# A change to a kernel

A Trainium2 kernel in raw Bass. Each change is traced through the code before it is run; then its result is given, and at the end why.

## The inputs

The reference program's inputs, by name, type and shape:

~~~text
L0_attn_x: float32 [1, 2048, 128]
L0_attn_W_in_o: float32 [128, 512]
L0_attn_b_in_o: float32 [512]
L0_attn_W_out_o: float32 [256, 128]
L0_attn_b_out_o: float32 [128]
L0_attn_W_in_i: float32 [256, 512]
L0_attn_conv_w: float32 [256, 4]
L0_attn_conv_b: float32 [256]
L0_attn_W_xp: float32 [256, 160]
L0_attn_W_dt: float32 [128, 256]
L0_attn_b_dt: float32 [256]
L0_attn_A_log: float32 [256, 16]
L0_attn_D_skip: float32 [256]
L0_attn_W_out_i: float32 [256, 256]
L0_ffn_ln1_w: float32 [128]
L0_ffn_ln1_b: float32 [128]
L0_ffn_q_w: float32 [128, 128]
L0_ffn_q_b: float32 [128]
L0_ffn_k_w: float32 [128, 128]
L0_ffn_k_b: float32 [128]
L0_ffn_v_w: float32 [128, 128]
L0_ffn_v_b: float32 [128]
L0_ffn_o_w: float32 [128, 128]
L0_ffn_o_b: float32 [128]
L0_ffn_ln2_w: float32 [128]
L0_ffn_ln2_b: float32 [128]
L0_ffn_router_w: float32 [128, 16]
L0_ffn_fc1_w: float32 [16, 128, 512]
L0_ffn_fc1_b: float32 [16, 512]
L0_ffn_fc2_w: float32 [16, 512, 128]
L0_ffn_fc2_b: float32 [16, 128]
L1_attn_Wq: float32 [128, 128]
L1_attn_Wk: float32 [128, 128]
L1_attn_Wv: float32 [128, 128]
L1_attn_Wo: float32 [128, 128]
L1_ffn_router_w: float32 [8, 128]
L1_ffn_experts_bias: float32 [8]
L1_ffn_w1: float32 [8, 128, 256]
L1_ffn_w3: float32 [8, 128, 256]
L1_ffn_w2: float32 [8, 256, 128]
L1_ffn_sw1: float32 [1, 128, 256]
L1_ffn_sw3: float32 [1, 128, 256]
L1_ffn_sw2: float32 [1, 256, 128]
~~~

## The kernel

This version passes the check below. Parts that the changes do not touch are left out, as marked.

~~~python
from contextlib import ExitStack
import concourse.bass as bass
from concourse import mybir
ALU = mybir.AluOpType
ACT = mybir.ActivationFunctionType
AX = mybir.AxisListType
F32 = mybir.dt.float32
BF16 = mybir.dt.bfloat16
I32 = mybir.dt.int32
P = 128
T = 2048
D = 128
NT = T // P
CW = 512
NC = T // CW
DI = 256
NM = DI // P
NS = 16
HALF = T // 2
EPS = 1e-5
# ... lines 21 to 30 left out
def program(nc, a, out):
    with ExitStack() as ctx:
        ctx.enter_context(nc.allow_non_contiguous_dma(reason="small per-channel vectors"))
        def sb(name, shape, dt=F32):
            return ctx.enter_context(nc.sbuf_tensor(name, shape, dt))
        def sem(name):
            return ctx.enter_context(nc.semaphore(name))
        arena = sb("arena", [P, 18, T])
        extra = sb("extra", [P, 4112])
        psum_a = ctx.enter_context(nc.psum_tensor("psum_a", [P, T], F32))
        psum_b = ctx.enter_context(nc.psum_tensor("psum_b", [P, T], F32))
        psum_ab = [psum_a, psum_b]
        def slot(i):
            return arena[:, i, :]
        def pair(i):
            return arena[:, i:i + 2, :]
        def tiled(ap):
            return ap.rearrange("p (t d) -> p t d", d=D)
        ident = sb("ident", [P, P])
        ident_bf = sb("ident_bf", [P, P], BF16)
        ones_row = sb("ones_row", [1, P])
        ones_bf = sb("ones_bf", [P, P], BF16)
        tri_bf = sb("tri_bf", [P, P], BF16)
        mask_q = sb("mask_q", [P, 2 * CW], BF16)
        mask_k = sb("mask_k", [P, P], BF16)
        select = sb("select", [96, 2 * NS, P], BF16)
        sum_groups = sb("sum_groups", [P, 32])
        w_in_o = sb("w_in_o", [P, 2 * DI])
        w_in_i = sb("w_in_i", [P, NM, 2 * DI])
# ... lines 60 to 65 stand in the diff
        conv_w = vec[:, 16:24].rearrange("p (m k) -> p m k", m=NM)
        q_b, k_b, q_b_scaled = vec[:, 24:25], vec[:, 25:26], vec[:, 26:27]
        a_neg = sb("a_neg", [P, NM, NS])
        rows = sb("rows", [P, 7, D])
        b_out_row, ln1_w, ln1_b, v_b_row, o_b_row, ln2_w, ln2_b = (rows[:, i, :] for i in range(7))
        w_att = [sb(f"w_att{i}", [P, 4, D]) for i in range(2)]
        w_raw = sb("w_raw", [P, 4, D])
        stats = sb("stats", [P, NT, 6])
# ... lines 74 to 88 stand in the diff
            return NC * (NORMS.index(name) + 1)
        def turn_normed(e, name, xn, filled):
            for c in range(NC):
                e.wait_ge(tile_normed, normed(name) - NC + c + 1)
                for t in range(4 * c, 4 * c + 4):
                    i = e.transpose(psum_a[:, t * P:(t + 1) * P], xn[:, t * P:(t + 1) * P], ident[:, :])
                i.then_inc(filled, 1)
        def read_turned(e, xT, filled, read):
            for c in range(NC):
                e.wait_ge(filled, c + 1)
                e.activation(xT[:, c * CW:(c + 1) * CW], psum_a[:, c * CW:(c + 1) * CW], ACT.Copy).then_inc(read, 1)
        counts = {"dve": 0, "act": 0, "pool": 0}
        def dve_link(e, ins):
            counts["dve"] += 1
            ins.then_inc(dve_step, 1)
            e.wait_ge(dve_step, counts["dve"])
        def act_link(e, ins):
            counts["act"] += 1
            ins.then_inc(act_step, 1)
            e.wait_ge(act_step, counts["act"])
        def pool_link(e, ins):
            counts["pool"] += 1
            ins.then_inc(pool_step, 1)
            e.wait_ge(pool_step, counts["pool"])
        def norm_dve(e, name, src, dst, affine=None):
            n = NORMS.index(name)
            with e.Fori(0, NC) as c:
                for k in range(4):
                    e.bn_stats(stats[:, bass.ds(4 * c + k, 1), :].rearrange("p a b -> p (a b)"),
                               src[:, ds(4 * c + k, D)]).then_inc(tile_stats, 1)
            e.wait_ge(tile_stats, NT * (n + 1))
            for t in range(NT):
                e.bn_aggr(meanvar[:, t, :], stats[:, t, :]).then_inc(tile_aggr, 1)
            e.wait_ge(tile_aggr, NT * (n + 1))
            e.tensor_scalar(spread[:, :], meanvar[:, :, 1], EPS, None, ALU.add).then_inc(var_ready, 1)
            e.wait_ge(std_ready, n + 1)
            e.reciprocal(spread[:, :], spread[:, :]).then_inc(rstd_ready, 1)
            e.wait_ge(rstd_ready, n + 1)
            for c in range(NC):
                for t in range(4 * c, 4 * c + 4):
                    i = e.tensor_scalar(dst[:, t * D:(t + 1) * D], src[:, t * D:(t + 1) * D], meanvar[:, t:t + 1, 0],
                                        spread[:, t:t + 1], ALU.subtract, ALU.mult)
                if affine is not None:
                    chunk = tiled(dst)[:, 4 * c:4 * c + 4, :]
                    for row, op in zip(affine, (ALU.mult, ALU.add)):
                        dve_link(e, i)
                        i = e.tensor_tensor(chunk, chunk, row.unsqueeze(1).to_broadcast([P, 4, D]), op)
                i.then_inc(tile_normed, 1)
            e.wait_ge(tile_normed, normed(name))
        def norm_act(e, name):
            e.wait_ge(var_ready, NORMS.index(name) + 1)
# ... lines 140 to 156 stand in the diff
        dBu = [arena[:, i, :].rearrange("p (m n) -> p m n", m=NM) for i in (4, 1)]
        NCB = 3
        c_rows = [extra[:, i * HALF:(i + 1) * HALF] for i in range(NCB)]
        hs = [arena[:, i, :].rearrange("p (m n) -> p m n", m=NM) for i in (15, 3)]
        hc = [[arena[:, 17, 0:HALF], arena[:, 17, HALF:T]], [arena[:, 16, HALF:T], extra[:, NCB * HALF:(NCB + 1) * HALF]]]
        STEPS = 2 * NS
        out_i = pair(7)
        x1 = slot(1)
# ... lines 165 to 178 stand in the diff
        c_loaded = [sem(f"c_loaded{i}") for i in range(NCB)]
        dA0_ready, dA1_ready = sem("dA0_ready"), sem("dA1_ready")
        dBu_done = sem("dBu_done")
        scan_done = sem("scan_done")
        hc0_done, hc1_done = sem("hc0_done"), sem("hc1_done")
        carry_saved = sem("carry_saved")
        y_added = sem("y_added")
# ... lines 186 to 196 stand in the diff
                (w_dt[:, :], a["L0_attn_W_dt"]),
                (b_dt, a["L0_attn_b_dt"].rearrange("(m p) -> p m", p=P)),
                (a_neg[:, :, :], a["L0_attn_A_log"].rearrange("(m p) n -> p m n", p=P)),
                (d_skip, a["L0_attn_D_skip"].rearrange("(m p) -> p m", p=P)),
                (w_out_i[:, :, :], a["L0_attn_W_out_i"].rearrange("(k p) n -> p k n", p=P)),
                (w_out_o[:, :, :], a["L0_attn_W_out_o"].rearrange("(k p) n -> p k n", p=P)),
                (b_out_row, row_of(a["L0_attn_b_out_o"])),
# ... lines 204 to 210 stand in the diff
            for i, (m, v) in enumerate([(ident[:, :], 0.0), (ident_bf[:, :], 0.0), (mask_q[:, :], 0.0),
                                        (tri_bf[:, :], 1.0), (mask_k[:, :], 0.0), (select[:, :, :], 0.0),
                                        (sum_groups[:, :], 0.0), (ones_bf[:, :], 1.0), (ones_row[:, :], 1.0)]):
                e.memset(m, v).then_inc(consts_zeroed, 1)
            e.wait_ge(consts_zeroed, 9)
            for m in (ident, ident_bf):
                e.affine_select(out=m[:, :], in_=m[:, :], compare_op=ALU.not_equal, fill=1.0, base=0,
                                pattern=[[-1, P]], channel_multiplier=1).then_inc(consts_ready, 1)
            e.affine_select(out=mask_q[:, 2 * CW - P:], in_=mask_q[:, 2 * CW - P:], compare_op=ALU.is_ge, fill=NEG, base=0,
                            pattern=[[-1, P]], channel_multiplier=1).then_inc(consts_ready, 1)
            e.affine_select(out=tri_bf[:, :], in_=tri_bf[:, :], compare_op=ALU.is_ge, fill=0.0, base=0,
                            pattern=[[1, P]], channel_multiplier=-1).then_inc(consts_ready, 1)
            e.affine_select(out=mask_k[:, :], in_=mask_k[:, :], compare_op=ALU.is_ge, fill=NEG, base=0,
                            pattern=[[1, P]], channel_multiplier=-1).then_inc(consts_ready, 1)
            for g in range(3):
                e.wait_ge(consts_ready, 5 + g)
                e.affine_select(out=select[32 * g:32 * g + 32, :, :], in_=select[32 * g:32 * g + 32, :, :],
                                compare_op=ALU.not_equal, fill=1.0, base=0,
                                pattern=[[-1, 2 * NS], [0, P]], channel_multiplier=1).then_inc(consts_ready, 1)
            for g in range(4):
                e.wait_ge(consts_ready, 8 + g)
                e.affine_select(out=sum_groups[32 * g:32 * g + 32, :], in_=sum_groups[32 * g:32 * g + 32, :],
                                compare_op=ALU.not_equal, fill=1.0, base=0,
                                pattern=[[-1, 32]], channel_multiplier=1).then_inc(consts_ready, 1)
# ... lines 235 to 243 stand in the diff
                for m in range(NM):
                    e.wait_ge(scan_done, 2 * step + m + 1)
                    if step >= 2:
# ... lines 247 to 256 stand in the diff
                h, n = step // NS, step % NS
# ... lines 258 to 298 stand in the diff
                    i = e.matmul(psum_a[:, c * CW:(c + 1) * CW], select[:, n, :],
                                 bc_parts[:, h * HALF + c * CW:h * HALF + (c + 1) * CW], start=True, stop=True)
                i.then_inc(b_spread, 1)
            def add_y(step):
                for m in range(NM):
                    e.wait_ge((hc0_done, hc1_done)[m], step + 1)
                    if step == NS:
                        e.wait_ge(yg_ready, 1)
                    for c in range(2):
                        i = e.matmul(psum_b[:, m * HALF + c * CW:m * HALF + (c + 1) * CW], ident[:, :], hc[step % 2][m][:, c * CW:(c + 1) * CW],
                                     start=(step % NS == 0), stop=(step % NS == NS - 1), skip_group_check=True)
                    i.then_inc(y_added, 1)
            spread_b(0)
            for step in range(STEPS):
                if step + 1 < STEPS:
                    spread_b(step + 1)
# ... lines 315 to 369 stand in the diff
            for step in range(STEPS):
                if step + 1 < STEPS:
                    if step:
                        e.wait_ge(scan_done, 2 * step)
                    decay(step + 1, 1, dA1[(step + 1) % 2], dA1_ready)
                    e.wait_ge(scan_done, 2 * step + 1)
                    decay(step + 1, 0, dA0, dA0_ready)
                if step < NS:
# ... lines 378 to 417 stand in the diff
                if step >= 2:
                    e.wait_ge(scan_done, 2 * step - 2)
                e.tensor_tensor(dBu[step % 2], du[:, :, h * HALF:(h + 1) * HALF], psum_a[:, 0:HALF].unsqueeze(1).to_broadcast([P, NM, HALF]),
                                ALU.mult).then_inc(dBu_done, 1)
            def gated(h):
                cols = slice(h * HALF, (h + 1) * HALF)
                e.wait_ge(y_added, (h + 1) * 2 * NS)
                for m in range(NM):
# ... lines 426 to 428 left out
                e.tensor_tensor(gate_in[:, :, cols], xc[:, :, cols], gate_in[:, :, cols], ALU.mult).then_inc(yg_ready, 1)
            e.wait_ge(c_stored, 16)
            weighted_input(0)
            for step in range(STEPS):
                h, n = step // NS, step % NS
                e.wait_ge(dBu_done, step + 1)
                for m in range(NM):
# ... lines 436 to 439 left out
                    if step >= 2:
                        e.wait_ge((hc0_done, hc1_done)[m], step - 1)
                        e.wait_ge(carry_saved, min(step - 1, NS))
                    start = 0.0 if h == 0 else carry[:, m, n:n + 1]
                    e.tensor_tensor_scan(hs[step % 2][:, m, :], (dA0, dA1[step % 2])[m], dBu[step % 2][:, m, :], start,
                                         ALU.mult, ALU.add).then_inc(scan_done, 1)
                if step + 1 < STEPS:
                    weighted_input(step + 1)
                if step == NS + 1:
                    gated(0)
# ... lines 450 to 460 stand in the diff
        for c in range(NC):
            for ks in ((0,), (1,), (2, 3)):
                SCORES.append((c, [(4 * c + k, k, CW - k * P, (k - ks[0]) * 2 * P) for k in ks], "diagonal", c))
# ... lines 464 to 480 left out
        def max_piece(*reads):
            at, products, taken = 0, [], []
            for i, c in reads:
                width = CW if c < i // 4 else tail(i)
# ... lines 485 to 541 left out
            return at if kind == "first" else at + (pair - 1) * LEN_RING["mid"]
        def phase(kind, b):
            return ring_start(kind, b) % NB
# ... lines 545 to 550 stand in the diff
            s = Attention()
            s.filled = sem(f"att{L}_filled")
            s.xT_read = sem(f"att{L}_xT_read")
            s.qkv_read = sem(f"att{L}_qkv_read")
            s.qk_split = sem(f"att{L}_qk_split")
            s.parts_stored = sem(f"att{L}_parts_stored")
            s.ring_filled = sem(f"att{L}_ring_filled")
            s.ring_freed = sem(f"att{L}_ring_freed")
            s.scores_filled = sem(f"att{L}_scores_filled")
            s.exp_done = sem(f"att{L}_exp_done")
            s.context_done = sem(f"att{L}_context_done")
            s.context_read = sem(f"att{L}_context_read")
            s.maxrow_split = sem(f"att{L}_maxrow_split")
            s.maxrow_turned = sem(f"att{L}_maxrow_turned")
            s.value_staged = sem(f"att{L}_value_staged")
            if wt_raw is not None:
                s.weights_turned, s.weights_read = sem(f"att{L}_weights_turned"), sem(f"att{L}_weights_read")
# ... lines 568 to 574 stand in the diff
            s.m_loaded = [sem(f"att{L}_m_loaded{b}") for b in range(2)]
            s.e_loaded = [sem(f"att{L}_e_loaded{b}") for b in range(2)]
            s.maxrow_loaded = [sem(f"att{L}_maxrow_loaded{b}") for b in range(2)]
            s.q_dram = nc.dram_tensor(f"q_parts{L}", [NH, 3, HD, T], BF16).ap()
            s.k_dram = nc.dram_tensor(f"k_parts{L}", [NH, 5, HD, T], BF16).ap()
            s.m_dram = nc.dram_tensor(f"max_rows{L}", [2, 3 * QT, P], BF16).ap()
            s.xn, s.xT = x_in, slot(3)
            s.q_parts = arena[:, 4:6, :].rearrange("p a n -> p (a n)").bitcast(BF16).rearrange("p (i n) -> p i n", i=4)
# ... lines 583 to 654 left out
        def att_pool(e, s):
# ... lines 656 to 663 left out
            def stage(h, b):
                e.tensor_copy(s.vs[:, b, :, ones_column(b) - HD:ones_column(b)], tiled(s.v)[:, :, bass.ds(h * HD, HD)]).then_inc(s.value_staged, 1)
            e.wait_ge(s.parts_stored, 8 * 16)
            e.memset(arena[:, 4:6, :], 0.0).then_inc(s.pool_set, 1)
# ... lines 668 to 693 left out
        def att_pe(e, s):
            if s.wt_raw is not None:
                e.wait_ge(tile_normed, normed(s.norm) - NC + 1)
# ... lines 697 to 716 left out
            def ring_piece(h, b, n, x):
                ps, kind, k = ring(n), x[0], x[1]
# ... lines 719 to 811 left out
        def att_act(e, s):
            if s.wt_raw is not None:
                e.wait_ge(s.weights_turned, 1)
                e.activation(s.w[:, :, :].rearrange("p a n -> p (a n)"), psum_b[:, 0:4 * P], ACT.Copy).then_inc(s.weights_read, 1)
            read_turned(e, s.xT, s.filled, s.xT_read)
            for n, (scale, bias) in enumerate(((SCORE_SCALE, q_b_scaled), (1.0, k_b))):
                e.wait_ge(s.filled, NC + n + 1)
                if s.L == 0:
                    e.activation(s.full[n], psum_ab[1 - n][:, :], ACT.Identity, scale=scale, bias=bias).then_inc(s.qkv_read, 1)
                else:
                    e.activation(s.full[n], psum_ab[1 - n][:, :], ACT.Copy, scale=scale).then_inc(s.qkv_read, 1)
            if s.L == 1:
                e.wait_ge(s.filled, NC + 3)
                e.activation(s.v, psum_b[:, :], ACT.Copy).then_inc(s.qkv_read, 1)
# ... lines 826 to 829 left out
            def read_context(kind, pair, b, c):
# ... lines 831 to 833 left out
                e.activation(s.oe[b][:, c, :], context_bank, ACT.Copy).then_inc(s.context_read, 1)
# ... lines 835 to 862 left out
            e.activation(s.ctxT, psum_a[:, :], ACT.Copy).then_inc(s.ctx_read, 1)
        def att_dve(e, s, finish):
            for n, parts in enumerate((s.q_parts, s.k_parts)):
# ... lines 866 to 869 left out
                e.tensor_tensor(parts[:, 2, :], s.rest, parts[:, 1, :], ALU.subtract).then_inc(s.qk_split, 1)
                e.wait_ge(s.qk_split, n + 1)
            if s.L == 0:
                e.wait_ge(s.filled, NC + 3)
                e.tensor_tensor(tiled(s.v), tiled(psum_b[:, :]), v_b_row.unsqueeze(1).to_broadcast([P, NT, D]), ALU.add).then_inc(s.qkv_read, 1)
# ... lines 875 to 881 left out
            def ring_read(pair, b, n, number, x):
                h, ps = 2 * pair + b + x[2], ring(n)
                e.wait_ge(s.ring_filled, number + 1)
                if x[0] == "max":
                    if MAX_PIECES[x[1]][1][0][4]:
                        e.sem_inc(s.masking, 1)
                    for i, c, at, length, masked in MAX_PIECES[x[1]][1]:
                        if masked:
                            e.wait_ge(consts_ready, CONSTS)
# ... lines 891 to 895 left out
                    if x[1] == NMAX - 1:
# ... lines 897 to 901 left out
                        e.tensor_tensor(s.mparts[:, 32:48], s.mrest, s.mparts[:, 16:32], ALU.subtract).then_inc(s.maxrow_split, 1)
                else:
                    e.tensor_copy(s.mrow[:, (b + 1) % 2, :], ps[0:48, 0:64].bitcast(BF16)).then_inc(s.maxrow_turned, 1)
# ... lines 905 to 909 left out
            def turn_read(pair, n, number):
                e.wait_ge(s.ring_filled, number + 1)
                got = ring(n)[:, 0:CW].rearrange("p (t c k) -> p c t k", t=4, c=NC)
                e.reciprocal(s.recip, got[:, :, :, 0:2 * (HD + 1)].rearrange("p c t (g j) -> p c t g j", g=2)[:, :, :, :, HD]).then_inc(s.recip_ready, 1)
# ... lines 914 to 939 left out
            e.wait_ge(s.filled, NC + 5)
            finish(e, s)
        hidden = slot(0)
# ... lines 943 to 949 stand in the diff
            names = ("q", "k", "v", "o")
            for i, n in enumerate(names):
                e.dma_start(w_att[0][:, i, :], a[f"L0_ffn_{n}_w"]).then_inc(attention_weights_loaded, 16)
                e.dma_start(w_raw[:, i, :], a[f"L1_attn_W{n}"]).then_inc(attention_weights_loaded, 16)
            for dst, src in ((q_b, "q_b"), (k_b, "k_b")):
                e.dma_start(dst, a[f"L0_ffn_{src}"].rearrange("(p a) -> p a", a=1)).then_inc(attention_weights_loaded, 16)
            for dst, src in ((ln1_w, "ln1_w"), (ln1_b, "ln1_b"), (v_b_row, "v_b"), (o_b_row, "o_b"), (ln2_w, "ln2_w"), (ln2_b, "ln2_b")):
                e.dma_start(dst, row_of(a[f"L0_ffn_{src}"])).then_inc(attention_weights_loaded, 16)
# ... lines 958 to 964 left out
        def att0_before_pool(e):
            e.wait_ge(attention_weights_loaded, 16 * ATT_LOADS)
            e.wait_ge(tile_normed, normed("ln_b1"))
            e.tensor_tensor(tiled(hidden), tiled(hidden), wide(o_b_row), ALU.add).then_inc(h_biased, 1)
            e.wait_ge(h_biased, 1)
        def att0_finish(e, s):
            e.wait_ge(h_biased, 1)
            e.tensor_tensor(hidden2, psum_b[:, :], hidden, ALU.add).then_inc(hidden2_ready, 1)
# ... lines 973 to 989 left out
        KF = F0 // P
# ... lines 991 to 1013 left out
        before = cut(2560, 512).rearrange("p (t s e) -> p t s e", s=2, e=E0)
# ... lines 1015 to 1038 left out
        def moe0_zero(e):
# ... lines 1040 to 1044 left out
            e.dma_start(eout_dram[SLOTS:SLOTS + P, :], zeros[:, 0:D]).then_inc(dram_zeroed, 16)
        ZEROED = 16 * (SLOTS // (P * 8) + 1)
        def moe0_sync(e):
# ... lines 1048 to 1059 left out
            e.wait_ge(scattered, 16 * 2 * NT)
# ... lines 1061 to 1069 left out
        def moe0_pool(e):
            e.wait_ge(hidden2_ready, 1)
            e.tensor_tensor(x2, x1, hidden2, ALU.add).then_inc(x12_ready, 1)
            e.wait_ge(x12_ready, 1)
            e.iota(ids_int, pattern=[[0, NT], [1, E0]], base=0, channel_multiplier=0).then_inc(moe_iota, 1)
            e.iota(dump_int, pattern=[[P, NT], [T, 2]], base=DUMP, channel_multiplier=1).then_inc(moe_iota, 1)
            e.wait_ge(routed, 1)
            e.wait_ge(dram_zeroed, ZEROED)
            for t in range(NT):
                for k in range(2):
                    e.indirect_dma_start(out=xin_dram, out_offset=bass.IndirectOffsetOnAxis(ap=scatter_int[:, 2 * t + k:2 * t + k + 1], axis=0),
                                         in_=xt[:, t * D:(t + 1) * D], in_offset=None).then_inc(scattered, 16)
# ... lines 1082 to 1137 left out
        def moe0_act(e):
# ... lines 1139 to 1141 left out
            e.activation(fc1_b, psum_b[:, CW:CW + E0 * KF], ACT.Copy).then_inc(fc1_b_read, 1)
            e.wait_ge(shifted_ready, 1)
            e.activation(probs, probs, ACT.Exp).then_inc(exp_ready, 1)
            e.wait_ge(fc1_b_read, 1)
            for x in range(E0):
# ... lines 1147 to 1150 left out
                for k in range(KF):
                    i = e.activation(h_exp[:, b, k, :], psum_ab[b][:, CW + k * CAP:CW + (k + 1) * CAP], ACT.Gelu,
                                     bias=fc1_b[:, x * KF + k:x * KF + k + 1])
                i.then_inc(h_ready, 1)
        def moe0_dve(e):
# ... lines 1156 to 1165 left out
            e.tensor_tensor(probs, logits, wide_e(largest), ALU.subtract).then_inc(shifted_ready, 1)
# ... lines 1167 to 1201 left out
            def inputs(x):
# ... lines 1203 to 1206 left out
                e.tensor_copy(x_expT[:, b, :], psum_ab[b][:, 0:CAP]).then_inc(x_exp_read, 1)
            def outputs(x):
# ... lines 1209 to 1212 left out
                e.tensor_scalar(y_exp[:, b, :, :], psum_ab[b][:, 3 * CW:3 * CW + CAP].rearrange("p (s d) -> p s d", d=D),
                                1.0 - 0.2, None, ALU.mult).then_inc(y_exp_ready, 1)
# ... lines 1215 to 1234 left out
        def att1_finish(e, s):
            e.tensor_tensor(x3, psum_b[:, :], x2, ALU.add).then_inc(x3_ready, 1)
# ... lines 1237 to 1278 left out
        def moe1_pool(e):
            e.wait_ge(x3_ready, 1)
            e.iota(ids1_int, pattern=[[0, NT], [1, E1]], base=0, channel_multiplier=0).then_inc(moe1_iota, 1)
        def moe1_pe(e):
# ... lines 1283 to 1291 left out
            def gate_up(c, b, u, first):
                ps = psum_ab[c % 2]
# ... lines 1294 to 1354 left out
        def moe1_dve(e):
# ... lines 1356 to 1374 left out
            def product(c, u, first=False):
                e.wait_ge(silu_ready, u + 1)
                if not first:
                    e.wait_ge(down_filled, u - 1)
                e.tensor_tensor(prod[:, c % 2, :, :].rearrange("p k n -> p (k n)"), silu_g[:, c % 2, :],
                                psum_ab[c % 2][:, KH * CW:2 * KH * CW], ALU.mult).then_inc(prod_ready, 1)
# ... lines 1381 to 1478 left out
~~~

## The check

Each version is built for the chip and then run in the instruction-level simulator with its race detector on. The run must end, and the outputs must be finite and agree with the reference within bounds. A version can fail by a data race, a semaphore race, a deadlock, NaN or inf, wrong values, a read of memory that it has not written, or a refusal by the build. The simulator fills memory that was never written with NaN and refuses most reads of bytes that still belong to an earlier tile. The race detector takes semaphore waits and drains, with what follows from them, as order. Queue order serves between TensorE's matmuls and transposes, except in the row-tile case below; on another engine it does not order a compute instruction's write after an earlier compute instruction's read, whatever the distance. It also counts as data races, when nothing orders them, two engines on one PSUM bank and 32-partition quadrant, reads included; two matmuls from different row tiles of one tiling mode into one bank and quadrant; and two Pool instructions in which different Q7 cores both read or both write the same 16 partitions, the cores being counted from each operand's start partition. A wait on an engine's compute instruction covers its earlier compute instructions. Most reads of SBUF or PSUM bytes last written under another tensor's name are refused, padding included.

## Change 1, to the kernel above

~~~diff
--- before.py
+++ after.py
@@ -60,6 +60,10 @@
         w_xp = sb("w_xp", [P, NM, P + 2 * NS])
         w_dt = sb("w_dt", [P, DI])
         w_out_i = sb("w_out_i", [P, NM, DI])
+        w_turned = sb("w_turned", [P, 2 * DI])
+        w_xz = sb("w_xz", [P, 2 * DI])
+        b_xz = sb("b_xz", [P, 2 * NM])
+        w_delta = sb("w_delta", [P, NM, DI])
         w_out_o = sb("w_out_o", [P, NM, D])
         vec = sb("vec", [P, 64])
         b_in, conv_b, b_dt, d_skip = vec[:, 0:4], vec[:, 4:6], vec[:, 6:8], vec[:, 8:10]
@@ -74,15 +78,15 @@
         meanvar = sb("meanvar", [P, NT, 2])
         spread = sb("spread", [P, NT])
         carry = sb("carry", [P, NM, NS])
-        x_loaded = sem("x_loaded")
-        mamba_weights_loaded = sem("mamba_weights_loaded")
+        x_loaded = [sem(f"x_loaded{i}") for i in range(2)]
+        early_loaded, mamba_weights_loaded = sem("early_loaded"), sem("mamba_weights_loaded")
         attention_weights_loaded = sem("attention_weights_loaded")
         consts_zeroed = sem("consts_zeroed")
         consts_ready = sem("consts_ready")
         dve_step = sem("dve_step")
         act_step = sem("act_step")
         pool_step = sem("pool_step")
-        NORMS = ["ln_a", "ln_b", "ln_b1", "ln_b2", "ln_c", "ln_d"]
+        NORMS = ["ln_b", "ln_b1", "ln_b2", "ln_c", "ln_d"]
         tile_stats, tile_aggr, var_ready, std_ready, rstd_ready, tile_normed = (
             sem(n) for n in ("tile_stats", "tile_aggr", "var_ready", "std_ready", "rstd_ready", "tile_normed"))
         def normed(name):
@@ -140,17 +144,19 @@
             e.activation(spread[:, :], spread[:, :], ACT.Sqrt).then_inc(std_ready, 1)
         x_tok = slot(0)
         xn, xT = slot(1), slot(2)
-        x_proj = [slot(3), slot(4)]
         gate_out = [slot(5), slot(6)]
         xm = extra[:, 0:2 * 2056].rearrange("p (m n) -> p m n", m=NM)
-        conv = [slot(7), slot(8)]
+        conv = pair(7)
         xc = pair(9)
         gate_in = pair(11)
-        dtT = slot(3)
         bc32 = arena[0:32, 4, :]
         bc_parts = arena[0:96, 16, :].bitcast(BF16)[:, 0:T]
         delta = pair(7)
-        sp_z, sp_w, sp_l = slot(13), slot(14), slot(15)
+        bc_rest, bc_mid = arena[0:32, 13, :], arena[0:32, 16, HALF:T].bitcast(BF16)
+        def half_slots(i, j, c):
+            return arena[:, (i, j)[c // 2], c % 2 * HALF:(c % 2 + 1) * HALF].rearrange("p (m n) -> p m n", m=NM)
+        sp_z = [half_slots(1, 3, c) for c in range(NC)]
+        sp_w = [half_slots(15, 17, c) for c in range(NC)]
         du = pair(13)
         dA0 = psum_a[:, HALF:T]
         dA1 = [arena[:, 2, b * HALF:(b + 1) * HALF] for b in range(2)]
@@ -165,14 +171,25 @@
         piece_filled = sem("piece_filled")
         piece_freed = sem("piece_freed")
         x_scaled = sem("x_with_bias")
-        xm_padded = sem("xm_padded")
         conv_done = sem("conv_done")
         xc_ready = sem("xc_ready")
         bc_split = sem("bc_split")
-        sp_z_ready, sp_w_ready, sp_l_ready, delta_ready = (sem(n) for n in ("sp_z_ready", "sp_w_ready", "sp_l_ready", "delta_ready"))
-        du_ready = sem("du_ready")
-        a_exp = sem("a_exp")
-        a_ready = sem("a_ready")
+        sp_abs, sp_z_ready, sp_w_ready, sp_l_ready, delta_ready = (sem(n) for n in ("sp_abs", "sp_z_ready", "sp_w_ready", "sp_l_ready", "delta_ready"))
+        var_a, std_a, xn_ready = sem("var_a"), sem("std_a"), sem("xn_ready")
+        NBANKS = 8
+        SETUP, FIRST, SECOND = 5, 3, 5
+        W_TURN, W_XZ, B_XZ, XP_TURN, W_DELTA = range(SETUP)
+        XT, XM = 0, 1
+        BC, DL, ZM = 0, 1, 3
+        def first_part(c, what):
+            return SETUP + FIRST * c + what
+        def second_part(c, what):
+            return SETUP + FIRST * NC + SECOND * c + what
+        def gate_part(c, m):
+            return SETUP + (FIRST + SECOND) * NC + NM * c + m
+        PIECES = gate_part(NC, 0)
+        def bank(n):
+            return psum_ab[n % NBANKS // 4][:, n % 4 * CW:(n % 4 + 1) * CW]
         b_spread = sem("b_spread")
         c_dram = nc.dram_tensor("c_rows", [NS, T], F32).ap()
         c_stored = sem("c_stored")
@@ -186,11 +203,17 @@
         yg_ready = sem("yg_ready")
         x1_ready = sem("x1_ready")
         def mamba_loads(e):
-            e.dma_start(tiled(x_tok), a["L0_attn_x"].rearrange("b (t p) d -> p (b t) d", p=P)).then_inc(x_loaded, 16)
+            x_rows = a["L0_attn_x"].rearrange("b (t p) d -> p (b t) d", p=P)
+            e.dma_start(tiled(x_tok)[:, 0:4, :], x_rows[:, 0:4, :]).then_inc(x_loaded[0], 16)
+            early = [
+                (w_in_o[:, :], a["L0_attn_W_in_o"]),
+                (w_in_i[:, :, :], a["L0_attn_W_in_i"].rearrange("(k p) n -> p k n", p=P)),
+                (b_in, a["L0_attn_b_in_o"].rearrange("(m p) -> p m", p=P)),
+            ]
+            for dst, src in early:
+                e.dma_start(dst, src).then_inc(early_loaded, 16)
+            e.dma_start(tiled(x_tok)[:, 4:NT, :], x_rows[:, 4:NT, :]).then_inc(x_loaded[1], 16)
             loads = [
-                (w_in_o[:, :], a["L0_attn_W_in_o"]),
-                (b_in, a["L0_attn_b_in_o"].rearrange("(m p) -> p m", p=P)),
-                (w_in_i[:, :, :], a["L0_attn_W_in_i"].rearrange("(k p) n -> p k n", p=P)),
                 (conv_w, a["L0_attn_conv_w"].rearrange("(m p) k -> p m k", p=P)),
                 (conv_b, a["L0_attn_conv_b"].rearrange("(m p) -> p m", p=P)),
                 (w_xp[:, :, :], a["L0_attn_W_xp"].rearrange("(k p) n -> p k n", p=P)),
@@ -204,7 +227,8 @@
             ]
             for dst, src in loads:
                 e.dma_start(dst, src).then_inc(mamba_weights_loaded, 16)
-        MAMBA_LOADS = 13
+        EARLY_LOADS = 3
+        MAMBA_LOADS = 10
         def row_of(v):
             return v.rearrange("(a n) -> a n", a=1).to_broadcast([P, v.shape[0]])
         def constants_pool(e):
@@ -235,9 +259,20 @@
         CONSTS = 12
         def mamba_pool(e):
             e.wait_ge(consts_ready, CONSTS)
-            e.memset(xm[:, :, 0:3], 0.0).then_inc(xm_padded, 1)
+            e.memset(xm[:, :, 0:3], 0.0).then_inc(consts_ready, 1)
+            for c in range(NC):
+                cols = slice(c * CW, (c + 1) * CW)
+                e.wait_ge(piece_freed, second_part(c, BC) + 1)
+                pool_link(e, e.tensor_copy(bc_parts[0:32, cols], bc32[:, cols]))
+                pool_link(e, e.tensor_tensor(bc_rest[:, cols], bc32[:, cols], bc_parts[0:32, cols], ALU.subtract))
+                e.tensor_copy(bc_parts[32:64, cols], bc_rest[:, cols])
+                pool_link(e, e.tensor_copy(bc_mid[:, cols], bc_rest[:, cols]))
+                e.wait_ge(piece_freed, second_part(c, DL + 1) + 1)
+                e.tensor_scalar(sp_z[c], delta[:, :, cols], 0.0, None, ALU.abs_max).then_inc(sp_abs, 1)
+                pool_link(e, e.tensor_tensor(bc_rest[:, cols], bc_rest[:, cols], bc_mid[:, cols], ALU.subtract))
+                e.tensor_copy(bc_parts[64:96, cols], bc_rest[:, cols]).then_inc(bc_split, 1)
             e.wait_ge(mamba_weights_loaded, 16 * MAMBA_LOADS)
-            e.wait_ge(tile_normed, normed("ln_a"))
+            e.wait_ge(xn_ready, NC)
             e.tensor_tensor(tiled(x_tok), tiled(x_tok), b_out_row.unsqueeze(1).to_broadcast([P, NT, D]), ALU.add).then_inc(x_scaled, 1)
             for step in range(STEPS):
                 e.wait_ge(c_loaded[step % NCB], 16 * (step // NCB + 1))
@@ -247,10 +282,10 @@
                         e.wait_ge(y_added, 2 * step - 3 + m)
                     e.tensor_tensor(hc[step % 2][m], hs[step % 2][:, m, :], c_rows[step % NCB], ALU.mult).then_inc((hc0_done, hc1_done)[m], 1)
         def mamba_sync(e):
-            e.wait_ge(piece_freed, 11)
+            e.wait_ge(piece_freed, second_part(NC - 1, BC) + 1)
             e.dma_start(c_dram[:, :], arena[NS:2 * NS, 4, :]).then_inc(c_stored, 16)
             e.wait_ge(c_stored, 16)
-            e.wait_ge(conv_done, NM)
+            e.wait_ge(conv_done, NM * NC)
             for step in range(STEPS):
                 if step >= NCB:
                     e.wait_ge(hc1_done, step - NCB + 1)
@@ -258,41 +293,60 @@
                 e.dma_start(c_rows[step % NCB], c_dram[n:n + 1, h * HALF:(h + 1) * HALF].to_broadcast([P, HALF])).then_inc(c_loaded[step % NCB], 16)
         def mamba_pe(e):
             e.wait_ge(consts_ready, CONSTS)
+            e.wait_ge(early_loaded, 16 * EARLY_LOADS)
+            def piece(n):
+                if n >= NBANKS:
+                    e.wait_ge(piece_freed, n - NBANKS + 1)
+                return bank(n)
+            def product(dst, lhs, rhs):
+                for k in range(len(lhs)):
+                    i = e.matmul(dst, lhs[k], rhs[k], start=(k == 0), stop=(k == len(lhs) - 1))
+                return i
+            ps = piece(W_TURN)
+            for k in range(NM):
+                i = e.transpose(ps[:, k * P:(k + 1) * P], w_in_o[:, k * P:(k + 1) * P], ident[:, :])
+            i.then_inc(piece_filled, 1)
+            e.wait_ge(piece_freed, W_TURN + 1)
+            product(piece(W_XZ), [w_turned[:, k * P:(k + 1) * P] for k in range(NM)], [w_in_i[:, k, :] for k in range(NM)]).then_inc(piece_filled, 1)
+            ps = piece(B_XZ)
+            for n in range(2 * NM):
+                i = product(ps[:, n:n + 1], [w_in_i[:, k, n * P:(n + 1) * P] for k in range(NM)], [b_in[:, k:k + 1] for k in range(NM)])
+            i.then_inc(piece_filled, 1)
             e.wait_ge(mamba_weights_loaded, 16 * MAMBA_LOADS)
-            def piece(n, emit, free=None):
-                if n >= 2:
-                    e.wait_ge(piece_freed, n - 1)
-                emit(psum_ab[n % 2]).then_inc(piece_filled, 1)
-            def transposes(ps):
-                for t in range(NT):
-                    i = e.transpose(ps[:, t * P:(t + 1) * P], xn[:, t * P:(t + 1) * P], ident[:, :])
-                return i
-            def product(lhs, rhs, m=P):
-                def emit(ps):
-                    for c in range(NC):
-                        for k in range(len(lhs)):
-                            i = e.matmul(ps[0:m, c * CW:(c + 1) * CW], lhs[k], rhs[k][:, c * CW:(c + 1) * CW],
-                                         start=(k == 0), stop=(k == len(lhs) - 1))
-                    return i
-                return emit
-            e.wait_ge(tile_normed, normed("ln_a"))
-            piece(0, transposes)
-            e.wait_ge(piece_freed, 1)
-            for m in range(4):
-                piece(1 + m, product([w_in_o[:, m * P:(m + 1) * P]], [xT]))
-            e.wait_ge(piece_freed, 3)
-            for m in range(4):
-                piece(5 + m, product([w_in_i[:, k, m * P:(m + 1) * P] for k in range(NM)], x_proj))
-            e.wait_ge(xc_ready, NM)
-            piece(9, product([w_xp[:, k, 0:P] for k in range(NM)], [xc[:, k, :] for k in range(NM)]))
-            piece(10, product([w_xp[:, k, P:P + 2 * NS] for k in range(NM)], [xc[:, k, :] for k in range(NM)], 2 * NS))
-            e.wait_ge(piece_freed, 10)
-            for m in range(NM):
-                piece(11 + m, product([w_dt[:, m * P:(m + 1) * P]], [dtT]))
-            e.wait_ge(piece_freed, 13)
-            e.wait_ge(bc_split, 1)
+            ps = piece(XP_TURN)
+            for k in range(NM):
+                i = e.transpose(ps[:, k * P:(k + 1) * P], w_xp[:, k, 0:P], ident[:, :])
+            i.then_inc(piece_filled, 1)
+            e.wait_ge(piece_freed, XP_TURN + 1)
+            ps = piece(W_DELTA)
+            for k in range(NM):
+                i = e.matmul(ps[:, k * DI:(k + 1) * DI], w_turned[:, DI + k * P:DI + (k + 1) * P], w_dt[:, :], start=True, stop=True)
+            i.then_inc(piece_filled, 1)
+            for c in range(NC):
+                e.wait_ge(xn_ready, c + 1)
+                ps = piece(first_part(c, XT))
+                for t in range(4):
+                    i = e.transpose(ps[:, t * P:(t + 1) * P], xn[:, (4 * c + t) * P:(4 * c + t + 1) * P], ident[:, :])
+                i.then_inc(piece_filled, 1)
+                e.wait_ge(piece_freed, first_part(c, XT) + 1)
+                for m in range(NM):
+                    product(piece(first_part(c, XM + m)), [w_xz[:, m * P:(m + 1) * P]], [xT[:, c * CW:(c + 1) * CW]]).then_inc(piece_filled, 1)
+            for c in range(NC):
+                cols = slice(c * CW, (c + 1) * CW)
+                e.wait_ge(xc_ready, c + 1)
+                xcs = [xc[:, k, cols] for k in range(NM)]
+                product(piece(second_part(c, BC))[0:2 * NS, :], [w_xp[:, k, P:P + 2 * NS] for k in range(NM)], xcs).then_inc(piece_filled, 1)
+                for m in range(NM):
+                    product(piece(second_part(c, DL + m)), [w_delta[:, k, m * P:(m + 1) * P] for k in range(NM)], xcs).then_inc(piece_filled, 1)
+                for m in range(NM):
+                    product(piece(second_part(c, ZM + m)), [w_xz[:, DI + m * P:DI + (m + 1) * P]], [xT[:, cols]]).then_inc(piece_filled, 1)
+            for c in range(NC):
+                for m in range(NM):
+                    product(piece(gate_part(c, m)), [w_in_o[:, DI + m * P:DI + (m + 1) * P]], [xT[:, c * CW:(c + 1) * CW]]).then_inc(piece_filled, 1)
+            e.wait_ge(piece_freed, PIECES)
             def spread_b(step):
                 h, n = step // NS, step % NS
+                e.wait_ge(bc_split, 2 * h + 2)
                 if step:
                     e.wait_ge(dBu_done, step)
                 for c in range(2):
@@ -315,55 +369,60 @@
                 if step:
                     add_y(step - 1)
             add_y(STEPS - 1)
-            def out_tokens(ps):
-                for t in range(NT):
-                    for k in range(NM):
-                        i = e.matmul(ps[:, t * P:(t + 1) * P], out_i[:, k, t * P:(t + 1) * P], w_out_o[:, k, :],
-                                     start=(k == 0), stop=(k == NM - 1))
-                return i
             e.wait_ge(yg_ready, 2)
             for m in range(NM):
-                piece(13 + m, product([w_out_i[:, k, m * P:(m + 1) * P] for k in range(NM)], [gate_in[:, k, :] for k in range(NM)]))
-            e.wait_ge(piece_freed, 15)
-            piece(15, out_tokens)
+                for c in range(NC):
+                    cols = slice(c * CW, (c + 1) * CW)
+                    i = product(psum_ab[1 - m][:, cols], [w_out_i[:, k, m * P:(m + 1) * P] for k in range(NM)], [gate_in[:, k, cols] for k in range(NM)])
+                i.then_inc(piece_filled, 1)
+            e.wait_ge(piece_freed, PIECES + NM)
+            for t in range(NT):
+                tile = slice(t * P, (t + 1) * P)
+                i = product(psum_b[:, tile], [out_i[:, k, tile] for k in range(NM)], [w_out_o[:, k, :] for k in range(NM)])
+            i.then_inc(piece_filled, 1)
         def mamba_act(e):
-            e.wait_ge(mamba_weights_loaded, 16 * MAMBA_LOADS)
-            norm_act(e, "ln_a")
-            e.activation(a_neg[:, :, :], a_neg[:, :, :], ACT.Exp).then_inc(a_exp, 1)
-            def read(n, dst, func, bias=None, m=P):
+            def std(n, tiles):
+                e.wait_ge(var_a, n + 1)
+                e.activation(spread[:, tiles], spread[:, tiles], ACT.Sqrt).then_inc(std_a, 1)
+            def read(n, dst, func, bias=None, m=P, width=CW):
                 e.wait_ge(piece_filled, n + 1)
                 if bias is None:
-                    e.activation(dst, psum_ab[n % 2][0:m, :], func).then_inc(piece_freed, 1)
+                    e.activation(dst, bank(n)[0:m, 0:width], func).then_inc(piece_freed, 1)
                 else:
-                    e.activation(dst, psum_ab[n % 2][0:m, :], func, bias=bias).then_inc(piece_freed, 1)
-            read(0, xT, ACT.Copy)
-            for m in range(NM):
-                read(1 + m, x_proj[m], ACT.Identity, b_in[:, m:m + 1])
-            for m in range(NM):
-                read(3 + m, gate_out[m], ACT.Sigmoid, b_in[:, 2 + m:3 + m])
-            for m in range(NM):
-                read(5 + m, xm[:, m, 3:3 + T], ACT.Copy)
-            for m in range(NM):
-                read(7 + m, gate_in[:, m, :], ACT.Silu)
-            for m in range(NM):
-                e.wait_ge(conv_done, m + 1)
-                e.activation(xc[:, m, :], conv[m], ACT.Silu).then_inc(xc_ready, 1)
-            read(9, dtT, ACT.Copy)
-            read(10, bc32, ACT.Copy, m=32)
-            for m in range(NM):
-                read(11 + m, delta[:, m, :], ACT.Identity, b_dt[:, m:m + 1])
-            e.wait_ge(piece_freed, 13)
-            for m in range(NM):
-                if m:
-                    e.wait_ge(delta_ready, m)
-                act_link(e, e.activation(sp_z, delta[:, m, :], ACT.Abs))
-                e.activation(sp_z, sp_z, ACT.Exp, scale=-1.0).then_inc(sp_z_ready, 1)
-                e.wait_ge(sp_w_ready, m + 1)
-                e.activation(sp_l, sp_w, ACT.Ln).then_inc(sp_l_ready, 1)
-            e.wait_ge(delta_ready, NM)
-            e.wait_ge(a_ready, 1)
+                    e.activation(dst, bank(n)[0:m, 0:width], func, bias=bias).then_inc(piece_freed, 1)
+            std(0, slice(0, 4))
+            read(W_TURN, w_turned[:, 0:DI], ACT.Copy, width=DI)
+            read(W_XZ, w_xz[:, :], ACT.Copy)
+            read(B_XZ, b_xz[:, :], ACT.Copy, width=2 * NM)
+            std(1, slice(4, NT))
+            read(XP_TURN, w_turned[:, DI:2 * DI], ACT.Copy, width=DI)
+            read(W_DELTA, w_delta[:, :, :].rearrange("p m n -> p (m n)"), ACT.Copy)
+            for c in range(NC):
+                read(first_part(c, XT), xT[:, c * CW:(c + 1) * CW], ACT.Copy)
+                for m in range(NM):
+                    read(first_part(c, XM + m), xm[:, m, 3 + c * CW:3 + (c + 1) * CW], ACT.Identity, b_xz[:, m:m + 1])
+            for c in range(NC):
+                cols = slice(c * CW, (c + 1) * CW)
+                e.wait_ge(conv_done, NM * (c + 1))
+                e.activation(xc[:, :, cols], conv[:, :, cols], ACT.Silu).then_inc(xc_ready, 1)
+                read(second_part(c, BC), bc32[:, cols], ACT.Copy, m=32)
+                for m in range(NM):
+                    read(second_part(c, DL + m), delta[:, m, cols], ACT.Identity, b_dt[:, m:m + 1])
+                for m in range(NM):
+                    read(second_part(c, ZM + m), gate_in[:, m, cols], ACT.Silu, b_xz[:, NM + m:NM + m + 1])
+            e.activation(a_neg[:, :, :], a_neg[:, :, :], ACT.Exp)
+            for c in range(NC):
+                e.wait_ge(sp_abs, c + 1)
+                e.activation(sp_z[c], sp_z[c], ACT.Exp, scale=-1.0).then_inc(sp_z_ready, 1)
+            for c in range(NC):
+                e.wait_ge(sp_w_ready, c + 1)
+                e.activation(sp_w[c], sp_w[c], ACT.Ln).then_inc(sp_l_ready, 1)
+            for c in range(NC):
+                for m in range(NM):
+                    read(gate_part(c, m), gate_out[m][:, c * CW:(c + 1) * CW], ACT.Sigmoid, b_in[:, 2 + m:3 + m])
             def decay(step, m, dst, done):
                 h, n = step // NS, step % NS
+                e.wait_ge(delta_ready, 2 * h + 2)
                 e.activation(dst, delta[:, m, h * HALF:(h + 1) * HALF], ACT.Exp, scale=a_neg[:, m, n:n + 1]).then_inc(done, 1)
             decay(0, 0, dA0, dA0_ready)
             decay(0, 1, dA1[0], dA1_ready)
@@ -378,40 +437,57 @@
                     e.wait_ge(scan_done, 2 * step + 2)
                     e.activation(carry[:, :, step:step + 1], hs[step % 2][:, :, HALF - 1:HALF], ACT.Copy).then_inc(carry_saved, 1)
         def mamba_dve(e):
-            e.wait_ge(x_loaded, 16)
-            norm_dve(e, "ln_a", x_tok, xn)
-            e.wait_ge(a_exp, 1)
-            e.tensor_scalar(a_neg[:, :, :], a_neg[:, :, :], -1.0, None, ALU.mult).then_inc(a_ready, 1)
-            e.wait_ge(xm_padded, 1)
+            def variances(n, tiles):
+                e.wait_ge(x_loaded[n], 16)
+                for t in range(tiles.start, tiles.stop):
+                    i = e.bn_stats(stats[:, t, :], x_tok[:, t * D:(t + 1) * D])
+                dve_link(e, i)
+                for t in range(tiles.start, tiles.stop):
+                    i = e.bn_aggr(meanvar[:, t, :], stats[:, t, :])
+                dve_link(e, i)
+                e.tensor_scalar(spread[:, tiles], meanvar[:, tiles, 1], EPS, None, ALU.add).then_inc(var_a, 1)
+            def normalize(n, tiles):
+                e.wait_ge(std_a, n + 1)
+                dve_link(e, e.reciprocal(spread[:, tiles], spread[:, tiles]))
+                for t in range(tiles.start, tiles.stop):
+                    i = e.tensor_scalar(xn[:, t * D:(t + 1) * D], x_tok[:, t * D:(t + 1) * D], meanvar[:, t:t + 1, 0],
+                                        spread[:, t:t + 1], ALU.subtract, ALU.mult)
+                    if t % 4 == 3:
+                        i.then_inc(xn_ready, 1)
+            variances(0, slice(0, 4))
+            normalize(0, slice(0, 4))
+            variances(1, slice(4, NT))
+            normalize(1, slice(4, NT))
+            e.wait_ge(consts_ready, CONSTS + 1)
             e.wait_ge(mamba_weights_loaded, 16 * MAMBA_LOADS)
-            for m in range(NM):
-                e.wait_ge(piece_freed, 6 + m)
-                dve_link(e, e.tensor_scalar(conv[m], xm[:, m, 0:T], conv_w[:, m, 0:1], conv_b[:, m:m + 1], ALU.mult, ALU.add))
-                for k in range(1, 4):
-                    i = e.scalar_tensor_tensor(conv[m], xm[:, m, k:k + T], conv_w[:, m, k:k + 1], conv[m], ALU.mult, ALU.add)
-                    if k < 3:
-                        dve_link(e, i)
-                    else:
-                        i.then_inc(conv_done, 1)
-            e.wait_ge(piece_freed, 11)
-            rest = arena[0:32, 17, :]
-            dve_link(e, e.tensor_copy(bc_parts[0:32, :], bc32))
-            dve_link(e, e.tensor_tensor(rest, bc32, bc_parts[0:32, :], ALU.subtract))
-            dve_link(e, e.tensor_copy(bc_parts[32:64, :], rest))
-            dve_link(e, e.tensor_copy(arena[0:32, 16, 1024:2048].bitcast(BF16), rest))
-            dve_link(e, e.tensor_tensor(rest, rest, arena[0:32, 16, 1024:2048].bitcast(BF16), ALU.subtract))
-            e.tensor_copy(bc_parts[64:96, :], rest).then_inc(bc_split, 1)
-            e.wait_ge(piece_freed, 13)
-            for m in range(NM):
-                e.wait_ge(sp_z_ready, m + 1)
-                e.tensor_scalar(sp_w, sp_z, 1.0, None, ALU.add).then_inc(sp_w_ready, 1)
-                e.wait_ge(sp_l_ready, m + 1)
-                dve_link(e, e.scalar_tensor_tensor(sp_z, sp_w, -1.0, sp_z, ALU.add, ALU.subtract))
-                dve_link(e, e.scalar_tensor_tensor(sp_l, delta[:, m, :], 0.0, sp_l, ALU.max, ALU.add))
-                e.tensor_tensor(delta[:, m, :], sp_l, sp_z, ALU.subtract).then_inc(delta_ready, 1)
-                e.wait_ge(delta_ready, m + 1)
-            e.tensor_tensor(du, delta, xc, ALU.mult).then_inc(du_ready, 1)
-            e.wait_ge(du_ready, 1)
+            for c in range(NC):
+                cols = slice(c * CW, (c + 1) * CW)
+                for m in range(NM):
+                    e.wait_ge(piece_freed, first_part(c, XM + m) + 1)
+                    taps = [xm[:, m, c * CW + k:c * CW + k + CW] for k in range(4)]
+                    dve_link(e, e.tensor_scalar(conv[:, m, cols], taps[0], conv_w[:, m, 0:1], conv_b[:, m:m + 1], ALU.mult, ALU.add))
+                    for k in range(1, 4):
+                        i = e.scalar_tensor_tensor(conv[:, m, cols], taps[k], conv_w[:, m, k:k + 1], conv[:, m, cols], ALU.mult, ALU.add)
+                        if k < 3:
+                            dve_link(e, i)
+                        else:
+                            i.then_inc(conv_done, 1)
+            for c in range(NC):
+                e.wait_ge(sp_z_ready, c + 1)
+                dve_link(e, e.tensor_scalar(sp_w[c], sp_z[c], 1.0, None, ALU.add))
+                e.scalar_tensor_tensor(sp_z[c], sp_w[c], -1.0, sp_z[c], ALU.add, ALU.subtract).then_inc(sp_w_ready, 1)
+                if c == 0:
+                    dve_link(e, e.tensor_scalar(a_neg[:, :, :], a_neg[:, :, :], -1.0, None, ALU.mult))
+            e.wait_ge(sp_w_ready, NC)
+            e.wait_ge(bc_split, NC)
+            for c in range(NC):
+                cols = slice(c * CW, (c + 1) * CW)
+                e.wait_ge(sp_l_ready, c + 1)
+                dve_link(e, e.scalar_tensor_tensor(sp_w[c], delta[:, :, cols], 0.0, sp_w[c], ALU.max, ALU.add))
+                e.tensor_tensor(delta[:, :, cols], sp_w[c], sp_z[c], ALU.subtract).then_inc(delta_ready, 1)
+                e.wait_ge(delta_ready, c + 1)
+                i = e.tensor_tensor(du[:, :, cols], delta[:, :, cols], xc[:, :, cols], ALU.mult)
+            dve_link(e, i)
             def weighted_input(step):
                 h = step // NS
                 e.wait_ge(b_spread, step + 1)
@@ -450,11 +526,11 @@
             gated(1)
             e.wait_ge(yg_ready, 2)
             for m in range(NM):
-                e.wait_ge(piece_filled, 14 + m)
-                e.tensor_tensor(out_i[:, m, :], psum_ab[(13 + m) % 2][:, :], gate_out[m], ALU.mult).then_inc(piece_freed, 1)
-            e.wait_ge(piece_filled, 16)
+                e.wait_ge(piece_filled, PIECES + m + 1)
+                e.tensor_tensor(out_i[:, m, :], psum_ab[1 - m][:, :], gate_out[m], ALU.mult).then_inc(piece_freed, 1)
+            e.wait_ge(piece_filled, PIECES + NM + 1)
             e.wait_ge(x_scaled, 1)
-            e.tensor_tensor(x1, psum_ab[15 % 2][:, :], x_tok, ALU.add).then_inc(x1_ready, 1)
+            e.tensor_tensor(x1, psum_b[:, :], x_tok, ALU.add).then_inc(x1_ready, 1)
             e.wait_ge(x1_ready, 1)
         QT = NT
         SCORES, DIAGONAL, FULL = [], {}, {}
@@ -545,6 +621,7 @@
         def summed(pair_after, kind):
             return first_piece(kind, pair_after, 0) + [x[0] for x in RINGS[kind][0]].index("sum") + 1
         LAST_SUM = first_piece("last", PAIRS - 1, 1) + len(RINGS["last"][1])
+        masking = sem("masking")
         class Attention:
             pass
         def attention(L, x_in, norm, w_cols, wt_raw):
@@ -568,7 +645,7 @@
             s.ctx_read = sem(f"att{L}_ctx_read")
             s.pool_set = sem(f"att{L}_pool_set")
             s.add_done = sem(f"att{L}_add_done")
-            s.masking = sem(f"att{L}_masking")
+            s.masking = masking
             s.split_step = sem(f"att{L}_split_step")
             s.recip_ready = sem(f"att{L}_recip_ready")
             s.maxrow_stored = sem(f"att{L}_maxrow_stored")
@@ -943,7 +1020,6 @@
         hidden2 = slot(2)
         att0 = attention(0, slot(2), "ln_b1", w_att[0], None)
         h_biased = sem("h_biased")
-        ln1_scaled = sem("ln1_scaled")
         hidden2_ready = sem("hidden2_ready")
         ATT_LOADS = 16
         def attention_loads(e):
~~~

### Trace

1. The diff, in order.
- SBUF: adds `w_turned`, `w_xz`, `b_xz`, `w_delta`.
- Semaphores: `x_loaded` becomes two, `early_loaded` is new, and "ln_a" leaves `NORMS`.
- Views: `conv = pair(7)`; `bc_rest` in slot 13, `bc_mid` in slot 16; `sp_z` in slots 1 and 3, `sp_w` in slots 15 and 17.
- Piece numbering: one PSUM bank per piece, eight banks, `PIECES`.
- Loads: x in two DMAs, 3 early loads, 10 later ones.
- Pool: pads `xm`, splits bc into three bf16 parts, and takes the absolute value.
- Sync: new wait values.
- PE: fused weights, chunked products, gate pieces, direct output products.
- Act: bank reads, softplus, gate reads, decay.
- DVE: variances, conv by chunk, softplus tail, `du`, output indices.
- `masking` is shared by both attentions; `ln1_scaled` goes.

2. Space. The new tensors take 2048 + 2048 + 16 + 2048 = 6160 B per partition. The printed tensors then sum to about 204,800 B against about 212,800 B, so more than 5 KiB is free among printed tensors. Semaphores: out go `xm_padded`, `du_ready`, `a_exp`, `a_ready`, `ln1_scaled` and one masking; in come one more `x_loaded`, `early_loaded`, `sp_abs`, `var_a`, `std_a`, `xn_ready`. Six against six. No printed line waits on `masking`.

3. Loads. `loads` keeps conv_w, conv_b, w_xp, w_dt, b_dt, a_neg, d_skip, w_out_i, w_out_o, b_out_row: 10, as `MAMBA_LOADS` says. Early is 3, which PE awaits as 48 before reading `w_in_o`.

4. Norm. `variances(0, slice(0, 4))` links stats, then aggr, then raises `var_a` to 1; Act answers `std_a` 1; the reciprocal is linked. `xn_ready` rises at t = 3, 7, 11, 15, so it ends at 4 = NC.

5. Fused weights. The `w_turned` chunk k holds the transpose of `w_in_o` chunk k, so lhsT.T @ rhs is W_in_o[:, k] @ w_in_i[k], summed over k: the right product. `b_xz` has four columns of two matmuls each, never interleaved, so each `start=True` clearing the bank's bits does no harm. `w_delta` holds w_xp[k] @ w_dt likewise. Its single-matmul groups use disjoint columns, 2 × 256 = 512.

6. Piece numbers. first_part(0,0) = 5, second_part(0,0) = 17, gate_part(0,0) = 37, PIECES = 45. Piece 8 uses bank 0 again and waits `piece_freed` 1; piece 44 (bank 4) waits 37. Act reads in numeric order, so no cycle appears: piece 6 waits `piece_freed` 6, which the XT read gives.

7. Does Act's read of `b_xz` as bias follow its own write? Act waits `piece_filled` 7, and PE issued piece 6 after `piece_freed` 6, which covers read 2. Ordered.

8. Conv and delta share slots 7 and 8. For c = 0, Act reads `conv[:, :, 0:512]`, then writes delta there. Between them `xc_ready` 1 lets PE fill pieces 17 to 19, and Act waits on `piece_filled` 19. Closed. The taps for c = 0 end at column 515, exactly what `3 + (c + 1) * CW` has written; columns 0 to 2 come from the memset, awaited through `CONSTS + 1`.

9. Slots 1 and 3. Pool writes `sp_z[0]` over `xn` after `piece_freed` 20, which implies every transposition of `xn` is done. `du` covers `bc_rest` only after `bc_split` 4. `weighted_input(0)` writes slot 4 after `c_stored` and `bc_split`. The `c_rows` loads wait for `conv_done` 8. All ordered.

10. Pool neighbours. For c = 3 the last instruction is `e.tensor_copy(bc_parts[64:96, cols], bc_rest[:, cols]).then_inc(bc_split, 1)`, with no `pool_link`. Counted from the output's start partition, cores 0 and 1 write partitions 64 to 95. Next come waits on `mamba_weights_loaded` and `xn_ready`, then the 128-partition add into `x_tok`, in which cores 4 and 5 write partitions 64 to 95. Does either wait imply that the copy finished? The weights are DMAs, and `xn_ready` comes from DVE long before; neither depends on `bc_split`. The Trainium skill's GPSIMD page states that consecutive Pool instructions are no barrier between the Q7 cores. The check counts different cores writing the same 16 partitions, so this pair is unordered. For c = 0 to 2 the next `pool_link` covers the copy before any 128-partition instruction.

11. The move from pieces to scan on Act. The old code had `e.wait_ge(piece_freed, 13)` after the delta reads; the new code has nothing there. Gate pieces 37 to 44 lie in banks 5, 6, 7, 0, 1, 2, 3, 4. Reads 42 and 43 therefore read psum_a columns 1024 to 2047. Then `decay(0, 0, dA0, dA0_ready)` writes `psum_a[:, HALF:T]`, the same bytes, on Act.

12. Does some wait between order that write after those reads? Read 44 waits `piece_filled` 45, and PE issued piece 44 after `piece_freed` 37 only, which covers reads 0 to 36. The decay waits `delta_ready` 2. DVE raises it after `sp_l_ready`, which Act increments before the gate reads, and after `bc_split`, whose Pool waits reach `piece_freed` 35. No path leads from reads 42 and 43 to the decay. On Act the check does not let queue order place a write after an earlier read, so this is a write-after-read race on `psum_a`, on every schedule.

13. PE at the same place does wait: `e.wait_ge(piece_freed, PIECES)` precedes `spread_b(0)`. `dA1[0]` in slot 2 overwrites `xT`, whose last PE read is covered by `piece_filled` 45. Only `dA0` is exposed.

14. Remaining. `a_neg` is exponentiated before `sp_z_ready` 1 and negated by DVE after that wait; `delta_ready` then covers it for decay. The softplus algebra is the old one. The output pieces use PIECES + m + 1 = 46, 47, then 48, matching PE's increments, and the psum_b, psum_a order `psum_ab[1 - m]` agrees on both engines.

15. Weighing. No deadlock, bad value or unwritten read appears in the printed lines. Two pairs lack order: the Pool copy against the `x_tok` add (step 10), and Act's gate reads 42 and 43 against the first decay into `dA0` (step 12). Both follow from the program text, so neither depends on timing. The forecast is a data race, reported at one of these two places.

Verdict before the run: it fails with a data race (chance of passing: 6 in 100).

### Result

The version was refused by the build.

~~~text
AssertionError: tensor_scalar on nc.gpsimd: op0=abs_max and op1=bypass must each be one of bypass, add, subtract, mult, max, min, is_equal, is_gt, is_ge, is_le, is_lt, the Pool engine's TENSOR_SCALAR op set (neuron-cc: NCC_IXCG966 "Instruction engine check failed (Pool)"; a bit-vector op pair is a Vector-engine-only form there, NCC_IBIR766). not_equal and the bit-vector ops run on nc.vector.tensor_scalar; divide, pow, mod and abs_max on neither engine's tensor_scalar
  line 1552, in kernel: program(nc, args, out)
  line 1493, in program: @block.gpsimd
  line 1497, in _: mamba_pool(e)
  line 271, in mamba_pool: e.tensor_scalar(sp_z[c], delta[:, :, cols], 0.0, None, ALU.abs_max).then_inc(sp_abs, 1)
~~~

## Trying a fix

The build stops at line 271 of the program: Pool's `tensor_scalar` is given `op0=abs_max`, outside the set that the message lists. The message adds that neither engine's `tensor_scalar` takes `abs_max`, so moving the line to DVE cures nothing. The change set this off when it took the absolute value from Act's `ACT.Abs`. The repair keeps it on Pool with listed operations: 2 * max(x, 0) - x equals |x|, by `max` with `mult`, then the subtraction that Pool already uses for bc. The second instruction reads the first's output, so a `pool_link` stands between; the last one raises `sp_abs`. No other printed `tensor_scalar` uses `abs_max`. The refusal also hid the unordered pairs of steps 10 and 12; each gets a wait.

~~~diff
--- before.py
+++ after.py
@@ -269,9 +269,11 @@
                 pool_link(e, e.tensor_copy(bc_mid[:, cols], bc_rest[:, cols]))
                 e.wait_ge(piece_freed, second_part(c, DL + 1) + 1)
-                e.tensor_scalar(sp_z[c], delta[:, :, cols], 0.0, None, ALU.abs_max).then_inc(sp_abs, 1)
+                pool_link(e, e.tensor_scalar(sp_z[c], delta[:, :, cols], 0.0, 2.0, ALU.max, ALU.mult))
+                e.tensor_tensor(sp_z[c], sp_z[c], delta[:, :, cols], ALU.subtract).then_inc(sp_abs, 1)
                 pool_link(e, e.tensor_tensor(bc_rest[:, cols], bc_rest[:, cols], bc_mid[:, cols], ALU.subtract))
                 e.tensor_copy(bc_parts[64:96, cols], bc_rest[:, cols]).then_inc(bc_split, 1)
             e.wait_ge(mamba_weights_loaded, 16 * MAMBA_LOADS)
             e.wait_ge(xn_ready, NC)
+            e.wait_ge(bc_split, NC)
             e.tensor_tensor(tiled(x_tok), tiled(x_tok), b_out_row.unsqueeze(1).to_broadcast([P, NT, D]), ALU.add).then_inc(x_scaled, 1)
             for step in range(STEPS):
@@ -425,4 +427,5 @@
                 e.wait_ge(delta_ready, 2 * h + 2)
                 e.activation(dst, delta[:, m, h * HALF:(h + 1) * HALF], ACT.Exp, scale=a_neg[:, m, n:n + 1]).then_inc(done, 1)
+            e.wait_ge(piece_freed, PIECES)
             decay(0, 0, dA0, dA0_ready)
             decay(0, 1, dA1[0], dA1_ready)
~~~

Both new Pool operations come from sets already accepted, doubling is exact in fp32, and `sp_abs` still rises once per chunk. The wait for `bc_split` 4 orders the last 32-partition copy before the `x_tok` add; `piece_freed` 45 orders the gate reads before `dA0`. Both counts are reached by the waiting engine itself, so no cycle arises. The remaining risks are the shared `masking`, on which no printed line waits, and Pool copies between partition ranges. Chance of passing: 73 in 100.

The patched version passed the check.

The pass confirms that Pool accepts `ALU.max` with `ALU.mult` and that the outputs stay within bounds; the patched version was not run on a chip. The absolute value remains on Pool, at the price of one more instruction and link per chunk. Keeping it there was a choice and not a need: before the change Act computed it with `ACT.Abs`, and that version passed. The Pool add can no longer overlap the last bc copy, and Act waits for its gate reads to finish before the first decay. Neither of those waits was tested alone.

## Why change 1 failed

The op set accepted by an engine is a build-time rule, and it is the message that gives it. The assertion comes at the first trip of the `c` loop, while `mamba_pool` is traced, before any ordering can be examined. Before the change the absolute value was an Act activation, so no Pool op set applied to it.

The trace in hindsight. Step 9's orderings hold, but it passed over the fault. It visited Pool's write of `sp_z[0]` and checked only that `xn` was dead, taking `ALU.abs_max` as a legal Pool op. Step 1 had noted that Pool "takes the absolute value", yet no step tested the op itself. The diff showed the sign: it moves the work from `ACT.Abs` to an ALU op that appears nowhere else in the printed kernel. Step 15's forecast of a race therefore named something that the build could not reach.

The two pairs without order were never reported, since the failing version did not build. Their reasoning holds on a recount: pieces 42 and 43 fall in banks 2 and 3, which are `psum_a[:, HALF:T]`. The patched version closes both, with `e.wait_ge(bc_split, NC)` on Pool before the `x_tok` add and `e.wait_ge(piece_freed, PIECES)` on Act before the decays. They were likely faults under the check behind the refusal, but no run showed either by itself.

To carry over. When a change gives `tensor_scalar` a new ALU op or moves it to another engine, check each of its ops against the set which that engine accepts before tracing any order. Here `abs_max` was outside Pool's set, and by the message DVE's `tensor_scalar` does not take it either.
